# A change to a kernel

A Trainium2 kernel in raw Bass. Each change is traced through the code before it is run; then its result is given, and at the end why.

## The inputs

From the reference program:

~~~python
kernel_name = 'mk_seq_postln_d1_jaxref_r4_40f791'
~~~

The reference program's inputs, by name, type and shape:

~~~text
L0_attn_hidden_states: float32 [16, 512, 256]
L0_attn_Wq: float32 [256, 256]
L0_attn_bq: float32 [256]
L0_attn_Wk: float32 [256, 256]
L0_attn_bk: float32 [256]
L0_attn_Wv: float32 [256, 256]
L0_attn_bv: float32 [256]
L0_attn_Wo: float32 [256, 256]
L0_attn_bo: float32 [256]
L0_ffn_w_gate: float32 [704, 256]
L0_ffn_w_up: float32 [704, 256]
L0_ffn_w_down: float32 [256, 704]
~~~

## The kernel

This version passes the check below. Parts that the changes do not touch are left out, as marked.

~~~python
from contextlib import ExitStack
import concourse.bass as bass
from concourse import mybir
F32 = mybir.dt.float32
F32R = mybir.dt.float32r
BF16 = mybir.dt.bfloat16
U16 = mybir.dt.uint16
U32 = mybir.dt.uint32
I32 = mybir.dt.int32
ALU = mybir.AluOpType
ACT = mybir.ActivationFunctionType
AX_X = mybir.AxisListType.X
P = 128
T = 4
HD = 16
BLK = 16
FEPS = 1e-6
LN_EPS = 1e-5
TINY = 1e-12
SHY = 1.0 + 2.0 ** -22
NEWTON = 3
LN_OPS = 4 + 3 * NEWTON
def need(eng, sem, count):
    if not (isinstance(count, int) and count <= 0):
        eng.wait_ge(sem, count)
def layer_kernel(nc, x_tok, x_feat, Wq, bq, Wk, bk, Wv, bv, Wo, bo, w_ffn, I, out):
    D, TOK = x_feat.shape
    NT = TOK // P
    NS = NT // T
    KC = D // P
    HB = P // HD
    NH = D // HD
    NW = w_ffn.shape[0]
    IC = NW // 3
    IP = IC * P
    DC = IC // KC
    HALF = I // 2
    NB = I // BLK
    XB = D // BLK
    with ExitStack() as ctx:
        def sb(name, shape, dt=F32):
            return ctx.enter_context(nc.sbuf_tensor(name, shape, dt))
        def sem(name):
            return ctx.enter_context(nc.semaphore(name))
# ... lines 45 to 53 left out
        ident = sb("ident", [P, P])
        mask = sb("mask", [P, KC, P])
        qkv_hi = sb("qkv_hi", [P, KC, 3 * D], F32R)
        qkv_lo = sb("qkv_lo", [P, KC, 3 * D], F32R)
        bias_f = sb("bias_f", [P, 3 * D])
        bias_r = sb("bias_r", [P, 3 * D], F32R)
        ones_r = sb("ones_r", [P, P], F32R)
        wo = sb("wo", [P, KC, D])
        bo_b = sb("bo_b", [P, D])
        wf_hi = sb("wf_hi", [P, KC, NW * P], F32R)
        wf_lo = sb("wf_lo", [P, KC, NW * P], F32R)
        SCRATCH = 14400
        scratch = sb("scratch", [P, SCRATCH])
        taken = [0]
        rounded = sb("rounded", [P, 20 * KC * P], F32R)
        taken_r = [0]
        def cube_r(a, b):
            at = taken_r[0]
            taken_r[0] = at + a * b
            return rounded[:, at:at + a * b].rearrange("p (a b) -> p a b", a=a)
        def part(words, dt=F32):
            at = taken[0]
            taken[0] = at + words
            assert taken[0] <= SCRATCH
            view = scratch[:, at:at + words]
            return view if dt == F32 else view.bitcast(dt)
        def cube(a, b):
            return part(a * b).rearrange("p (a b) -> p a b", a=a)
        w_qkv = part(KC * 3 * D).rearrange("p (c n) -> p c n", c=KC)
        w_raw = part(D)
        w_xn = part(D)
        w_bf = part(D // 2, BF16)
        w_mg = part(D // 2, BF16)
        w_c = part(D // 2, BF16)
        w_g = part(D // 2, BF16)
        w_q = part(D)
        w_mx, w_sc, w_s2, w_inv = (part(XB) for _ in range(4))
        xt_raw = [cube(KC, P) for _ in range(T)]
        xt_hi = [cube_r(KC, P) for _ in range(T)]
        xt_lo = [cube_r(KC, P) for _ in range(T)]
        x_in = [part(D) for _ in range(T)]
        x_bo = [part(D) for _ in range(T)]
        qt_hi = [cube_r(KC, P) for _ in range(T)]
        qt_lo = [cube_r(KC, P) for _ in range(T)]
        c_hi = cube_r(KC, D)
        c_lo = cube_r(KC, D)
        prob = [part(2 * D) for _ in range(2)]
        feat = [part(2 * D) for _ in range(2)]
        v_sb = [part(D) for _ in range(2)]
        hmax = [part(2 * NH) for _ in range(2)]
        hsum = [part(2 * NH) for _ in range(2)]
        hrec = [part(2 * NH) for _ in range(2)]
        kv_m = cube(KC, P)
        taken[0] = taken_r[0] = 0
        xqt_hi = [cube_r(KC, P) for _ in range(2)]
        xqt_lo = [cube_r(KC, P) for _ in range(2)]
        hqt_hi = [cube_r(IC, P) for _ in range(2)]
        hqt_lo = [cube_r(IC, P) for _ in range(2)]
        gated = [part(HALF) for _ in range(2)]
        hid = [part(I) for _ in range(2)]
        hxn = [part(I) for _ in range(2)]
        hbf = [part(I // 2, BF16) for _ in range(2)]
        hmg = [part(I // 2, BF16) for _ in range(2)]
        hc = [part(I // 2, BF16) for _ in range(2)]
        hg = [part(I // 2, BF16) for _ in range(2)]
        hq = [part(IP) for _ in range(2)]
        bmx, bsc, bs2, binv = ([part(NB) for _ in range(2)] for _ in range(4))
        e_xn = [part(2 * D) for _ in range(2)]
        e_bf, e_mg, e_c, e_g = ([part(D, BF16) for _ in range(2)] for _ in range(4))
        e_mx, e_sc, e_s2, e_inv = ([part(2 * XB) for _ in range(2)] for _ in range(4))
        xq = part(T * D)
        o_t = [part(D) for _ in range(T)]
        bank = [ctx.enter_context(nc.psum_tensor(f"bank{k}", [P, 512], F32)) for k in range(6)]
        wide = ctx.enter_context(nc.psum_tensor("wide", [P, 1024], F32))
        pqk, pv = bank[0:2], bank[2:4]
        pqt, pkv = bank[4], bank[5]
        pc, po = wide[:, 0:512], wide[:, 512:1024]
        pg, pu = [bank[0], bank[2]], [bank[1], bank[3]]
        pxt, pd = bank[4], bank[5]
        ld_qkv, ld_bias, ld_wo, st_out = sem("ld_qkv"), sem("ld_bias"), sem("ld_wo"), [sem(f"st_out{k}") for k in range(T)]
        ld_w = sem("ld_w")
        ld_xt = [sem(f"ld_xt{k}") for k in range(T)]
        ld_x = [sem(f"ld_x{k}") for k in range(T)]
        consts, pads = sem("consts"), sem("pads")
        wq_hi_s, wq_lo_s, bias_s = sem("wq_hi_s"), sem("wq_lo_s"), sem("bias_s")
        w_max, w_s2s, w_invs, w_scs, w_xns, w_bfs, w_ands, w_mgs, w_cs, w_gs, w_qs, w_t, w_his, w_los = (
            sem(f"w_{k}") for k in "max s2 inv sc xn bf and mg c g q t hi lo".split())
        a_xhi, a_xlo, a_xbo, a_qk, a_qkv, a_max, a_sub, a_exp, a_v, a_sum, a_eps, a_rec, a_feat = (
            sem(f"a_{k}") for k in "xhi xlo xbo qk qkv max sub exp v sum eps rec feat".split())
        a_post, a_qhi, a_qlo, a_kvm, a_c, a_chi, a_clo, a_out, a_res, a_sm, a_nm, a_sq, a_ln, a_x1 = (
            sem(f"a_{k}") for k in "post qhi qlo kvm c chi clo out res sm nm sq ln x1".split())
# ... lines 145 to 152 left out
        block = ctx.enter_context(nc.Block())
        A_FROM, A_LOOP, A_TO = -1, (4, NS - 1), NS + 4
        B_FROM, B_LOOP, B_TO = -2, (4, NS - 2), NS + 3
        def live(i, t, ahead=0):
            return not isinstance(i, int) or 0 <= T * i + t + ahead < NT
        def live_seq(i, ahead=0, count=NS):
            return not isinstance(i, int) or 0 <= i + ahead < count
        def pair(i, t, ahead):
            return 2 * i + (t + ahead) // 2, (t + ahead) // 2 % 2
        def run(eng, first, loop, end, steps):
            for i in range(first, loop[0]):
                steps(i)
            with eng.Fori(loop[0], loop[1]) as i:
                steps(i)
            for i in range(loop[1], end):
                steps(i)
        def rows(m):
            return bass.ds(m * D, D)
        def heads(ap):
            return ap.rearrange("p (h d) -> p h d", d=HD)
        def blocks(ap):
            return ap.rearrange("p (b e) -> p b e", e=BLK)
        def over(ap, n, e=BLK):
            return ap.unsqueeze(2).broadcast_to((P, n, e))
        @block.sync
        def _(sp):
            for k, w in enumerate((Wq, Wk, Wv)):
                sp.dma_start(w_qkv[:, :, k * D:(k + 1) * D],
                             w.rearrange("(c p) n -> p c n", p=P)).then_inc(ld_qkv, 16)
            for k, b in enumerate((bq, bk, bv)):
                for row in (0, 32):
                    sp.dma_start(bias_f[row:row + 1, k * D:(k + 1) * D],
                                 b.rearrange("(a n) -> a n", a=1)).then_inc(ld_bias, 16)
            sp.dma_start(wo[:, :, :], Wo.rearrange("(c p) n -> p c n", p=P)).then_inc(ld_wo, 16)
            sp.dma_start(bo_b[:, :], bo.rearrange("(a n) -> a n", a=1).broadcast_to((P, D))).then_inc(ld_wo, 16)
            def loads(i):
                for t in range(T):
                    m = T * i + t
                    if live(i, t):
                        need(sp, a_xhi, m - T + 1)
                        need(sp, a_xlo, m - T + 1)
                        sp.dma_start(xt_raw[t],
                                     x_feat.rearrange("(c p) n -> p c n", p=P)[:, :, bass.ds(m * P, P)]
                                     ).then_inc(ld_xt[t], 16)
                    if live(i, t, -6):
                        s = (t - 6) % T
                        need(sp, a_xbo, m - 6 - T + 1)
                        sp.dma_start(x_in[s], x_tok[bass.ds((m - 6) * P, P), :]).then_inc(ld_x[s], 16)
            run(sp, 0, A_LOOP, NS + 3, loads)
            def stores(i):
                for t in range(T):
                    m = T * i + t
                    sp.wait_ge(y_o, m + 1)
                    sp.dma_start(out[bass.ds(m * P, P), :], o_t[t]).then_inc(st_out[t], 16)
            with sp.Fori(0, NS) as i:
                stores(i)
            for t in range(T):
                sp.wait_ge(st_out[t], 16 * NS)
        @block.gpsimd
        def _(pool):
# ... lines 213 to 223 left out
            pool.affine_select(out=band, in_=band, compare_op=ALU.is_ge, fill=0.0, base=0,
                               pattern=[[0, KC], [-HD, HB], [0, HD]], channel_multiplier=1).then_inc(consts, 1)
            pool.wait_ge(consts, 4)
            pool.affine_select(out=band, in_=band, compare_op=ALU.is_ge, fill=0.0, base=HD - 1,
                               pattern=[[0, KC], [HD, HB], [0, HD]], channel_multiplier=-1).then_inc(consts, 1)
            pool.wait_ge(ld_wo, 32)
            def attention(i):
                for t in range(T):
                    m = T * i + t
                    if live(i, t, -2):
                        b = t % 2
                        need(pool, a_rec, m - 1)
                        need(pool, a_post, m - 3)
                        pool.tensor_tensor(heads(feat[b]), heads(prob[b]), over(hrec[b], 2 * NH, HD),
                                           ALU.mult).then_inc(a_feat, 1)
                    if live(i, t, 2):
                        s = (t + 2) % T
                        need(pool, a_xhi, m + 3)
                        need(pool, a_qkv, m + 2 - T + 1)
                        pool.tensor_tensor(xt_lo[s], xt_raw[s], xt_hi[s].bitcast(F32),
                                           ALU.subtract).then_inc(a_xlo, 1)
                    if live(i, t, -6):
                        s = (t - 6) % T
                        need(pool, ld_x[s], 16 * (i - 1 if t >= 2 else i - 2) + 16)
                        need(pool, a_res, m - 6 - T + 1)
                        pool.tensor_tensor(x_bo[s], x_in[s], bo_b[:, :], ALU.add).then_inc(a_xbo, 1)
                    if t == 1 and live_seq(i, 0, NW):
                        need(pool, w_invs, i + 1)
                        need(pool, w_cs, i)
                        need(pool, w_bfs, i)
                        pool.tensor_tensor(blocks(w_xn), blocks(w_raw), over(w_inv, XB), ALU.mult).then_inc(w_xns, 1)
                    if t == 3 and live_seq(i, 0, NW):
                        need(pool, w_t, i)
                        need(pool, w_scs, i + 1)
                        need(pool, w_gs, i + 1)
                        pool.tensor_tensor(blocks(w_q), blocks(w_g), over(w_sc, XB), ALU.mult).then_inc(w_qs, 1)
            run(pool, A_FROM, A_LOOP, A_TO, attention)
            pool.wait_ge(a_feat, NT)
            pool.wait_ge(a_post, NT)
            pool.wait_ge(a_kvm, NS)
            pool.wait_ge(a_res, NT)
            pool.wait_ge(w_t, NW)
            pool.memset(hq[0][:, I:IP], 0.0)
            pool.memset(hq[1][:, I:IP], 0.0).then_inc(pads, 1)
            def ffn(i):
                for t in range(T):
                    m = T * i + t
                    b, b1 = t % 2, (t + 1) % 2
                    if live(i, t, -2):
                        need(pool, h_xn, m - 1)
                        need(pool, h_g, m - 3)
                        need(pool, h_mg, m - 1)
                        pool.tensor_tensor(hc[b], hxn[b], hmg[b], ALU.add).then_inc(h_c, 1)
                    if live(i, t, 2):
                        s = (t + 2) % T
                        p, e = pair(i, t, 2)
                        half = slice(t % 2 * D, (t % 2 + 1) * D)
                        scales = slice(t % 2 * XB, (t % 2 + 1) * XB)
                        need(pool, e_gs, p + 1)
                        need(pool, x_t, m + 2 - T + 1)
                        need(pool, e_scs, p + 1)
                        pool.tensor_tensor(blocks(xq[:, s * D:(s + 1) * D]), blocks(e_g[e][:, half]),
                                           over(e_sc[e][:, scales], XB), ALU.mult).then_inc(x_q, 1)
                    if live(i, t, -1):
                        need(pool, h_q, m - 2)
                        need(pool, h_c, m - 2)
                        need(pool, h_bf, m - 2)
                        need(pool, h_inv, m)
                        pool.tensor_tensor(blocks(hxn[b1]), blocks(hid[b1]), over(binv[b1], NB),
                                           ALU.mult).then_inc(h_xn, 1)
                        pool.tensor_scalar(bsc[b1], bmx[b1], 1.0 / 6.0, TINY, ALU.mult, ALU.max).then_inc(h_sc, 1)
                    if live(i, t, -2):
                        need(pool, h_sc, m - 1)
                        need(pool, h_t, m - 3)
                        need(pool, h_g, m - 1)
                        pool.tensor_tensor(blocks(hq[b][:, 0:I]), blocks(hg[b]), over(bsc[b], NB),
                                           ALU.mult).then_inc(h_q, 1)
                    if t % 2 and live(i, t, 5):
                        p, e = pair(i, t, 5)
                        need(pool, e_invs, p + 1)
                        need(pool, e_cs, p - 1)
                        need(pool, e_bfs, p - 1)
                        pool.tensor_tensor(blocks(e_xn[e]), blocks(res[:, bass.ds(p * 2 * D, 2 * D)]),
                                           over(e_inv[e], 2 * XB), ALU.mult).then_inc(e_xns, 1)
            run(pool, B_FROM, B_LOOP, B_TO, ffn)
        @block.scalar
        def _(act):
            act.wait_ge(ld_qkv, 48)
            act.activation(qkv_hi[:, :, :], w_qkv, ACT.Copy).then_inc(wq_hi_s, 1)
            def row_sums(n, norm, ready, sm):
                at = bass.ds(n + norm * NT, 1)
                need(act, sm, n)
                need(act, ready, n + 1)
                act.activation(dump[:, 0, :], res[:, rows(n)], ACT.Copy, accum_out=row_sum[:, at]).then_inc(sm, 1)
            def minus_mean(n, norm, sm, nm):
                at = bass.ds(n + norm * NT, 1)
                need(act, sm, n + 1)
                act.activation(row_nm[:, at], row_sum[:, at], ACT.Copy, scale=-1.0 / D).then_inc(nm, 1)
            def squares(n, norm, nm, sq):
                at = bass.ds(n + norm * NT, 1)
                need(act, sq, n)
                need(act, nm, n + 1)
                act.activation(dump[:, 1, :], res[:, rows(n)], ACT.Square, bias=row_nm[:, at],
                               accum_out=row_sq[:, at]).then_inc(sq, 1)
            def normalise(n, dst, ln, count, done):
                need(act, ln, count)
                act.activation(dst, res[:, rows(n)], ACT.Identity, bias=nbias[:, bass.ds(n, 1)],
                               scale=rstd[:, bass.ds(n, 1)]).then_inc(done, 1)
            def attention(i):
                for t in range(T):
                    m = T * i + t
                    b1 = (t - 1) % 2
                    if live(i, t, -1):
                        need(act, a_sub, m)
                        act.activation(prob[b1], prob[b1], ACT.Exp).then_inc(a_exp, 1)
                    if live(i, t, -1):
                        need(act, a_qkv, m)
                        need(act, a_post, m - 2)
                        act.activation(v_sb[b1], pv[b1][:, 0:D], ACT.Copy).then_inc(a_v, 1)
                    if t == 2 and live_seq(i, 0, NW):
                        need(act, w_mgs, i)
                        need(act, w_xns, i + 1)
                        act.activation(w_bf, w_xn, ACT.Copy).then_inc(w_bfs, 1)
                    if t == 2 and live_seq(i, 1, NW):
                        need(act, w_max, i + 1)
                        need(act, w_xns, i + 1)
                        act.dma_start(w_raw, w_ffn.rearrange("j p n -> (j p) n")[bass.ds((i + 1) * P, P), :]
                                      ).then_inc(ld_w, 16)
                    if live(i, t, 2):
                        s = (t + 2) % T
                        need(act, ld_xt[s], 16 * (i + 1 if t >= 2 else i) + 16)
                        need(act, a_qkv, m + 2 - T + 1)
                        act.activation(xt_hi[s], xt_raw[s], ACT.Copy).then_inc(a_xhi, 1)
                    if live(i, t, -3):
                        s = (t - 3) % T
                        need(act, a_post, m - 2)
                        need(act, a_out, m - 3 - T + 1)
                        act.activation(qt_hi[s], pqt[:, 0:KC * P].rearrange("p (c n) -> p c n", c=KC),
                                       ACT.Copy).then_inc(a_qhi, 1)
                    if t == 2 and live_seq(i, -1):
                        need(act, a_c, i)
                        need(act, a_out, T * (i - 1))
                        act.activation(c_hi[:, :, :], pc.rearrange("p (c n) -> p c n", c=KC),
                                       ACT.Copy).then_inc(a_chi, 1)
                    if t == 0 and live_seq(i, -1, NW):
                        need(act, w_t, i)
                        act.activation(wf_hi[:, :, bass.ds((i - 1) * P, P)],
                                       pc[:, 0:D].rearrange("p (c n) -> p c n", c=KC), ACT.Copy).then_inc(w_his, 1)
                    if live(i, t, -8):
                        row_sums(m - 8, 0, a_res, a_sm)
                    if live(i, t, -9):
                        minus_mean(m - 9, 0, a_sm, a_nm)
                    if live(i, t, -10):
                        squares(m - 10, 0, a_nm, a_sq)
                    if live(i, t, -16):
                        normalise(m - 16, res[:, rows(m - 16)], a_ln, LN_OPS * (i - 3), a_x1)
            run(act, A_FROM, A_LOOP, A_TO, attention)
            def ffn(i):
                for t in range(T):
                    m = T * i + t
                    b, b1 = t % 2, (t + 1) % 2
                    if live(i, t, -1):
                        need(act, gu_b, m)
                        need(act, h_b, m - 1)
                        act.activation(gated[1], pg[1][:, 0:HALF], ACT.Silu).then_inc(si_b, 1)
# ... lines 389 to 414 left out
                    if live(i, t, -1):
                        need(act, h_xn, m)
                        need(act, h_mg, m - 2)
                        act.activation(hbf[b1], hxn[b1], ACT.Copy).then_inc(h_bf, 1)
                    if live(i, t, -5):
                        minus_mean(m - 5, 1, y_sm, y_nm)
            act.wait_ge(a_feat, NT)
            act.wait_ge(a_post, NT)
            act.wait_ge(a_res, NT)
            run(act, B_FROM, B_LOOP, B_TO, ffn)
        @block.vector
        def _(dve):
            dve.wait_ge(consts, 5)
            dve.wait_ge(wq_hi_s, 1)
            dve.tensor_tensor(qkv_lo[:, :, :], w_qkv, qkv_hi[:, :, :].bitcast(F32), ALU.subtract).then_inc(wq_lo_s, 1)
# ... lines 430 to 436 left out
            def layer_norm(k, seq, norm, done, sq):
                at = bass.ds(seq * T, T)
                stat = bass.ds(seq * T + norm * NT, T)
                y = rstd[:, at]
                if k == 0:
                    need(dve, done, seq * LN_OPS)
                    need(dve, sq, T * (seq + 1))
                    op = dve.tensor_scalar(ln_v[:, :], row_sq[:, stat], 1.0 / D, LN_EPS, ALU.mult, ALU.add)
                else:
                    dve.wait_ge(done, seq * LN_OPS + k)
                    if k == 1:
                        op = dve.tensor_scalar(ln_h[:, :], ln_v[:, :].bitcast(U32), 1, None,
# ... lines 449 to 458 left out
                    else:
                        op = dve.scalar_tensor_tensor(y, ln_u[:, :], 1.5, y, ALU.add, ALU.mult)
                op.then_inc(done, 1)
            def attention(i):
                for t in range(T):
                    m = T * i + t
                    b, b1 = t % 2, (t - 1) % 2
                    def ln(k):
                        if t >= 2 and live_seq(i, -3):
                            k += 7 if t == 3 else 0
                            if k < LN_OPS:
                                layer_norm(k, i - 3, 0, a_ln, a_sq)
# ... lines 471 to 542 left out
                    if t == 2 and live_seq(i, 0, NW):
                        need(dve, w_mgs, i + 1)
                        need(dve, w_gs, i)
                        dve.tensor_tensor(w_c, w_xn, w_mg, ALU.add).then_inc(w_cs, 1)
                    if t == 0 and live_seq(i, -1, NW):
                        need(dve, w_his, i)
                        dve.tensor_tensor(wf_lo[:, :, bass.ds((i - 1) * P, P)],
                                          pc[:, 0:D].rearrange("p (c n) -> p c n", c=KC),
                                          wf_hi[:, :, bass.ds((i - 1) * P, P)].bitcast(F32),
                                          ALU.subtract).then_inc(w_los, 1)
                    if t == 2 and live_seq(i, -1):
                        need(dve, a_chi, i)
                        need(dve, a_out, T * (i - 1))
                        dve.tensor_tensor(c_lo[:, :, :], pc.rearrange("p (c n) -> p c n", c=KC),
                                          c_hi[:, :, :].bitcast(F32), ALU.subtract).then_inc(a_clo, 1)
                    ln(6)
            run(dve, A_FROM, A_LOOP, A_TO, attention)
            def ffn(i):
                for t in range(T):
                    m = T * i + t
                    b, b1 = t % 2, (t + 1) % 2
                    even, odd = t % 2 == 0, t % 2 == 1
                    def ln(k):
                        if t >= 2 and live_seq(i, -2):
                            k += 7 if t == 3 else 0
                            if k < LN_OPS:
                                layer_norm(k, i - 2, 1, y_ln, y_sq)
# ... lines 570 to 670 left out
                    if live(i, t, -1):
                        need(dve, h_and, m)
                        need(dve, h_c, m - 2)
                        need(dve, h_g, m - 2)
                        dve.tensor_scalar(hmg[b1], hbf[b1], 1.0, 96.0, ALU.max, ALU.mult).then_inc(h_mg, 1)
            run(dve, B_FROM, B_LOOP, B_TO, ffn)
        @block.tensor
        def _(pe):
            def three(dst, x_hi_ap, x_lo_ap, w_hi_ap, w_lo_ap, chunks, first=True):
                terms = [(x, w, c) for c in range(chunks)
                         for x, w in ((x_hi_ap, w_hi_ap), (x_hi_ap, w_lo_ap), (x_lo_ap, w_hi_ap))]
                for n, (x, w, c) in enumerate(terms):
                    last = pe.matmul(dst, x(c), w(c), start=first and n == 0, stop=n == len(terms) - 1)
                return last
            pe.wait_ge(consts, 3)
            pe.wait_ge(wq_lo_s, 1)
            pe.wait_ge(bias_s, 3)
            pe.wait_ge(ld_wo, 32)
            def qkv(dst, t, lo, hi):
                pe.matmul(dst, ones_r[:, :], bias_r[:, lo:hi], start=True, stop=False)
                return three(dst, lambda c: xt_hi[t][:, c, :], lambda c: xt_lo[t][:, c, :],
                             lambda c: qkv_hi[:, c, lo:hi], lambda c: qkv_lo[:, c, lo:hi], KC, first=False)
            def attention(i):
                for t in range(T):
                    m = T * i + t
                    b = t % 2
                    if live(i, t):
                        need(pe, a_xlo, m + 1)
                        need(pe, a_sub, m - 1)
                        qkv(pqk[b][:, :], t, 0, 2 * D).then_inc(a_qk, 1)
                    if live(i, t, -7):
                        s = (t - 7) % T
                        need(pe, a_qlo, m - 6)
                        need(pe, a_clo, i - 1 if t < 3 else i)
                        need(pe, a_res, m - 7)
                        three(po[:, 0:D], lambda c: qt_hi[s][:, c, :], lambda c: qt_lo[s][:, c, :],
                              lambda c: c_hi[:, c, :], lambda c: c_lo[:, c, :], KC).then_inc(a_out, 1)
                    if t == 0 and live_seq(i, -1, NW):
                        need(pe, w_qs, i)
                        need(pe, a_clo, min(i - 2, NS) if isinstance(i, int) else i - 2)
                        for c in range(KC):
                            last = pe.transpose(pc[:, c * P:(c + 1) * P], w_q[:, c * P:(c + 1) * P], ident[:, :])
                        last.then_inc(w_t, 1)
                    if t == 2 and live_seq(i, -1):
                        need(pe, a_kvm, i)
# ... lines 716 to 723 left out
                    if live(i, t, -2):
# ... lines 725 to 732 left out
                        for c in range(KC):
                            last = pe.matmul(pkv[:, c * P:(c + 1) * P], v_sb[b][:, c * P:(c + 1) * P],
                                             feat[b][:, D + c * P:D + (c + 1) * P],
                                             start=s == 0 and c == 0, stop=s == T - 1, skip_group_check=True)
                        last.then_inc(a_post, 1)
            run(pe, A_FROM, A_LOOP, A_TO, attention)
            pe.wait_ge(a_res, NT)
            pe.wait_ge(a_clo, NS)
            pe.wait_ge(a_sub, NT)
            pe.wait_ge(a_v, NT)
            pe.wait_ge(a_qlo, NT)
            pe.wait_ge(w_los, NW)
            pe.wait_ge(pads, 1)
            def gate_up(h, b):
                for dst, at in ((pg[h], 0), (pu[h], IP)):
                    cols = slice(at + h * HALF, at + (h + 1) * HALF)
                    last = three(dst[:, 0:HALF], lambda c: xqt_hi[b][:, c, :], lambda c: xqt_lo[b][:, c, :],
                                 lambda c: wf_hi[:, c, cols], lambda c: wf_lo[:, c, cols], KC)
                return last
            def down(w):
                return lambda k: w[:, k // DC, 2 * IP + (k % DC) * D:2 * IP + (k % DC + 1) * D]
            def ffn(i):
                for t in range(T):
                    m = T * i + t
                    b, b1 = t % 2, (t + 1) % 2
                    if live(i, t):
                        need(pe, x_lo, m + 1)
                        need(pe, h_a, m)
                        gate_up(0, b).then_inc(gu_a, 1)
                    if live(i, t, -3):
                        need(pe, h_q, m - 2)
                        need(pe, h_lo, m - 3)
                        for c in range(IC):
                            last = pe.transpose(wide[:, c * P:(c + 1) * P], hq[b1][:, c * P:(c + 1) * P], ident[:, :])
                        last.then_inc(h_t, 1)
                    if live(i, t, 1):
                        s = (t + 1) % T
                        need(pe, x_q, m + 2)
                        need(pe, x_lo, m + 1)
                        for c in range(KC):
                            last = pe.transpose(pxt[:, c * P:(c + 1) * P],
                                                xq[:, s * D + c * P:s * D + (c + 1) * P], ident[:, :])
                        last.then_inc(x_t, 1)
                    if live(i, t, -4):
                        need(pe, h_lo, m - 3)
                        need(pe, y_s, m - 4)
                        three(pd[:, 0:D], lambda c: hqt_hi[b][:, c, :], lambda c: hqt_lo[b][:, c, :],
                              down(wf_hi), down(wf_lo), IC).then_inc(d_s, 1)
                    if live(i, t):
                        need(pe, h_b, m)
                        gate_up(1, b).then_inc(gu_b, 1)
            run(pe, B_FROM, B_LOOP, B_TO, ffn)
_ATTN = [f"L0_attn_{n}" for n in ("Wq", "bq", "Wk", "bk", "Wv", "bv", "Wo", "bo")]
def ffn_pieces(np, gate, up, down):
    hidden, width = gate.shape
# ... lines 788 to 793 left out
def kernel(**inputs):
# ... lines 795 to 805 left out
    args = [nc.dram_tensor(n, a.shape, mybir.dt.from_np(a.dtype), kind="ExternalInput").ap()
            for n, a in arrays.items()]
    out = nc.dram_tensor("out", tokens.shape, F32, kind="ExternalOutput").ap()
# ... lines 809 to 812 left out
~~~

## The check

Each version is built for the chip and then run in the instruction-level simulator with its race detector on. The run must end, and the outputs must be finite and agree with the reference within bounds. A version can fail by a data race, a semaphore race, a deadlock, NaN or inf, wrong values, a read of memory that it has not written, or a refusal by the build. The simulator fills memory that was never written with NaN and refuses most reads of bytes that still belong to an earlier tile.

## Change 1, to the kernel above

~~~diff
--- before.py
+++ after.py
@@ -55,14 +55,13 @@
         mask = sb("mask", [P, KC, P])
         qkv_hi = sb("qkv_hi", [P, KC, 3 * D], F32R)
         qkv_lo = sb("qkv_lo", [P, KC, 3 * D], F32R)
-        bias_f = sb("bias_f", [P, 3 * D])
         bias_r = sb("bias_r", [P, 3 * D], F32R)
         ones_r = sb("ones_r", [P, P], F32R)
         wo = sb("wo", [P, KC, D])
         bo_b = sb("bo_b", [P, D])
         wf_hi = sb("wf_hi", [P, KC, NW * P], F32R)
         wf_lo = sb("wf_lo", [P, KC, NW * P], F32R)
-        SCRATCH = 14400
+        SCRATCH = 15552
         scratch = sb("scratch", [P, SCRATCH])
         taken = [0]
         rounded = sb("rounded", [P, 20 * KC * P], F32R)
@@ -80,49 +79,52 @@
         def cube(a, b):
             return part(a * b).rearrange("p (a b) -> p a b", a=a)
         w_qkv = part(KC * 3 * D).rearrange("p (c n) -> p c n", c=KC)
-        w_raw = part(D)
-        w_xn = part(D)
-        w_bf = part(D // 2, BF16)
-        w_mg = part(D // 2, BF16)
-        w_c = part(D // 2, BF16)
-        w_g = part(D // 2, BF16)
-        w_q = part(D)
-        w_mx, w_sc, w_s2, w_inv = (part(XB) for _ in range(4))
         xt_raw = [cube(KC, P) for _ in range(T)]
+        bias_f = scratch[:, taken[0]:taken[0] + 3 * D]
+        prob = [part(2 * D) for _ in range(2)]
+        feat = [part(2 * D) for _ in range(2)]
+        v_sb = [part(D) for _ in range(2)]
+        hmax, hsum, hrec = ([part(2 * NH) for _ in range(2)] for _ in range(3))
+        kv_m = cube(KC, P)
+        until_post = taken[0]
+        x_in = [part(D) for _ in range(T)]
+        until_x_in = taken[0]
+        x_bo = [part(D) for _ in range(T)]
+        until_x_bo = taken[0]
         xt_hi = [cube_r(KC, P) for _ in range(T)]
         xt_lo = [cube_r(KC, P) for _ in range(T)]
-        x_in = [part(D) for _ in range(T)]
-        x_bo = [part(D) for _ in range(T)]
         qt_hi = [cube_r(KC, P) for _ in range(T)]
         qt_lo = [cube_r(KC, P) for _ in range(T)]
         c_hi = cube_r(KC, D)
         c_lo = cube_r(KC, D)
-        prob = [part(2 * D) for _ in range(2)]
-        feat = [part(2 * D) for _ in range(2)]
-        v_sb = [part(D) for _ in range(2)]
-        hmax = [part(2 * NH) for _ in range(2)]
-        hsum = [part(2 * NH) for _ in range(2)]
-        hrec = [part(2 * NH) for _ in range(2)]
-        kv_m = cube(KC, P)
+        w_raw = part(D)
+        w_xn = part(D)
+        w_bf, w_mg, w_c, w_g = (part(D // 2, BF16) for _ in range(4))
+        w_q = part(D)
+        w_mx, w_sc, w_s2, w_inv = (part(XB) for _ in range(4))
+        e_xn = [part(2 * D) for _ in range(2)]
+        e_bf, e_mg, e_c, e_g = ([part(D, BF16) for _ in range(2)] for _ in range(4))
+        e_mx, e_sc, e_s2, e_inv = ([part(2 * XB) for _ in range(2)] for _ in range(4))
+        xq = part(T * D)
+        hc = [part(I // 2, BF16) for _ in range(2)]
+        hq = [part(IP) for _ in range(2)]
         taken[0] = taken_r[0] = 0
         xqt_hi = [cube_r(KC, P) for _ in range(2)]
         xqt_lo = [cube_r(KC, P) for _ in range(2)]
         hqt_hi = [cube_r(IC, P) for _ in range(2)]
         hqt_lo = [cube_r(IC, P) for _ in range(2)]
+        assert taken_r[0] <= 16 * KC * P
         gated = [part(HALF) for _ in range(2)]
-        hid = [part(I) for _ in range(2)]
-        hxn = [part(I) for _ in range(2)]
-        hbf = [part(I // 2, BF16) for _ in range(2)]
-        hmg = [part(I // 2, BF16) for _ in range(2)]
-        hc = [part(I // 2, BF16) for _ in range(2)]
+        hid, hxn = ([part(I) for _ in range(2)] for _ in range(2))
+        hbf, hmg = ([part(I // 2, BF16) for _ in range(2)] for _ in range(2))
+        bmx, bsc, bs2, binv = ([part(NB) for _ in range(2)] for _ in range(4))
+        assert taken[0] <= until_post
+        taken[0] = until_post
+        o_t = [part(D) for _ in range(T)]
+        assert taken[0] <= until_x_in
+        taken[0] = until_x_in
         hg = [part(I // 2, BF16) for _ in range(2)]
-        hq = [part(IP) for _ in range(2)]
-        bmx, bsc, bs2, binv = ([part(NB) for _ in range(2)] for _ in range(4))
-        e_xn = [part(2 * D) for _ in range(2)]
-        e_bf, e_mg, e_c, e_g = ([part(D, BF16) for _ in range(2)] for _ in range(4))
-        e_mx, e_sc, e_s2, e_inv = ([part(2 * XB) for _ in range(2)] for _ in range(4))
-        xq = part(T * D)
-        o_t = [part(D) for _ in range(T)]
+        assert taken[0] <= until_x_bo
         bank = [ctx.enter_context(nc.psum_tensor(f"bank{k}", [P, 512], F32)) for k in range(6)]
         wide = ctx.enter_context(nc.psum_tensor("wide", [P, 1024], F32))
         pqk, pv = bank[0:2], bank[2:4]
@@ -134,7 +136,7 @@
         ld_w = sem("ld_w")
         ld_xt = [sem(f"ld_xt{k}") for k in range(T)]
         ld_x = [sem(f"ld_x{k}") for k in range(T)]
-        consts, pads = sem("consts"), sem("pads")
+        consts = sem("consts")
         wq_hi_s, wq_lo_s, bias_s = sem("wq_hi_s"), sem("wq_lo_s"), sem("bias_s")
         w_max, w_s2s, w_invs, w_scs, w_xns, w_bfs, w_ands, w_mgs, w_cs, w_gs, w_qs, w_t, w_his, w_los = (
             sem(f"w_{k}") for k in "max s2 inv sc xn bf and mg c g q t hi lo".split())
@@ -153,19 +155,31 @@
         block = ctx.enter_context(nc.Block())
         A_FROM, A_LOOP, A_TO = -1, (4, NS - 1), NS + 4
         B_FROM, B_LOOP, B_TO = -2, (4, NS - 2), NS + 3
+        JOIN = NS + 1
         def live(i, t, ahead=0):
             return not isinstance(i, int) or 0 <= T * i + t + ahead < NT
         def live_seq(i, ahead=0, count=NS):
             return not isinstance(i, int) or 0 <= i + ahead < count
         def pair(i, t, ahead):
             return 2 * i + (t + ahead) // 2, (t + ahead) // 2 % 2
-        def run(eng, first, loop, end, steps):
-            for i in range(first, loop[0]):
-                steps(i)
-            with eng.Fori(loop[0], loop[1]) as i:
-                steps(i)
-            for i in range(loop[1], end):
-                steps(i)
+        def run(eng, attention, ffn):
+            for i in range(A_FROM, A_LOOP[0]):
+                attention(i)
+            with eng.Fori(*A_LOOP) as i:
+                attention(i)
+            for i in range(A_LOOP[1], A_TO):
+                for t in range(T):
+                    attention(i, [t])
+                    if i - JOIN >= B_FROM:
+                        ffn(i - JOIN, [t])
+            for i in range(A_TO - JOIN, B_LOOP[0]):
+                ffn(i)
+            with eng.Fori(*B_LOOP) as i:
+                ffn(i)
+            for i in range(B_LOOP[1], B_TO):
+                ffn(i)
+        def w_bank(i):
+            return pkv if isinstance(i, int) and i > NS else pc
         def rows(m):
             return bass.ds(m * D, D)
         def heads(ap):
@@ -179,12 +193,6 @@
             for k, w in enumerate((Wq, Wk, Wv)):
                 sp.dma_start(w_qkv[:, :, k * D:(k + 1) * D],
                              w.rearrange("(c p) n -> p c n", p=P)).then_inc(ld_qkv, 16)
-            for k, b in enumerate((bq, bk, bv)):
-                for row in (0, 32):
-                    sp.dma_start(bias_f[row:row + 1, k * D:(k + 1) * D],
-                                 b.rearrange("(a n) -> a n", a=1)).then_inc(ld_bias, 16)
-            sp.dma_start(wo[:, :, :], Wo.rearrange("(c p) n -> p c n", p=P)).then_inc(ld_wo, 16)
-            sp.dma_start(bo_b[:, :], bo.rearrange("(a n) -> a n", a=1).broadcast_to((P, D))).then_inc(ld_wo, 16)
             def loads(i):
                 for t in range(T):
                     m = T * i + t
@@ -198,7 +206,15 @@
                         s = (t - 6) % T
                         need(sp, a_xbo, m - 6 - T + 1)
                         sp.dma_start(x_in[s], x_tok[bass.ds((m - 6) * P, P), :]).then_inc(ld_x[s], 16)
-            run(sp, 0, A_LOOP, NS + 3, loads)
+            loads(0)
+            sp.dma_start(wo[:, :, :], Wo.rearrange("(c p) n -> p c n", p=P)).then_inc(ld_wo, 16)
+            sp.dma_start(bo_b[:, :], bo.rearrange("(a n) -> a n", a=1).broadcast_to((P, D))).then_inc(ld_wo, 16)
+            for i in range(1, A_LOOP[0]):
+                loads(i)
+            with sp.Fori(*A_LOOP) as i:
+                loads(i)
+            for i in range(A_LOOP[1], NS + 2):
+                loads(i)
             def stores(i):
                 for t in range(T):
                     m = T * i + t
@@ -226,9 +242,10 @@
             pool.wait_ge(consts, 4)
             pool.affine_select(out=band, in_=band, compare_op=ALU.is_ge, fill=0.0, base=HD - 1,
                                pattern=[[0, KC], [HD, HB], [0, HD]], channel_multiplier=-1).then_inc(consts, 1)
-            pool.wait_ge(ld_wo, 32)
-            def attention(i):
-                for t in range(T):
+            pool.memset(hq[0][:, I:IP], 0.0)
+            pool.memset(hq[1][:, I:IP], 0.0).then_inc(consts, 1)
+            def attention(i, steps=range(T)):
+                for t in steps:
                     m = T * i + t
                     if live(i, t, -2):
                         b = t % 2
@@ -244,6 +261,8 @@
                                            ALU.subtract).then_inc(a_xlo, 1)
                     if live(i, t, -6):
                         s = (t - 6) % T
+                        if isinstance(i, int) and i < A_LOOP[0]:
+                            pool.wait_ge(ld_wo, 32)
                         need(pool, ld_x[s], 16 * (i - 1 if t >= 2 else i - 2) + 16)
                         need(pool, a_res, m - 6 - T + 1)
                         pool.tensor_tensor(x_bo[s], x_in[s], bo_b[:, :], ALU.add).then_inc(a_xbo, 1)
@@ -257,18 +276,14 @@
                         need(pool, w_scs, i + 1)
                         need(pool, w_gs, i + 1)
                         pool.tensor_tensor(blocks(w_q), blocks(w_g), over(w_sc, XB), ALU.mult).then_inc(w_qs, 1)
-            run(pool, A_FROM, A_LOOP, A_TO, attention)
-            pool.wait_ge(a_feat, NT)
-            pool.wait_ge(a_post, NT)
-            pool.wait_ge(a_kvm, NS)
-            pool.wait_ge(a_res, NT)
-            pool.wait_ge(w_t, NW)
-            pool.memset(hq[0][:, I:IP], 0.0)
-            pool.memset(hq[1][:, I:IP], 0.0).then_inc(pads, 1)
-            def ffn(i):
-                for t in range(T):
+            def ffn(i, steps=range(T)):
+                for t in steps:
                     m = T * i + t
                     b, b1 = t % 2, (t + 1) % 2
+                    if isinstance(i, int) and (i, t) == (0, 0):
+                        pool.wait_ge(a_feat, NT)
+                        pool.wait_ge(a_post, NT)
+                        pool.wait_ge(a_c, NS)
                     if live(i, t, -2):
                         need(pool, h_xn, m - 1)
                         need(pool, h_g, m - 3)
@@ -305,14 +320,21 @@
                         need(pool, e_bfs, p - 1)
                         pool.tensor_tensor(blocks(e_xn[e]), blocks(res[:, bass.ds(p * 2 * D, 2 * D)]),
                                            over(e_inv[e], 2 * XB), ALU.mult).then_inc(e_xns, 1)
-            run(pool, B_FROM, B_LOOP, B_TO, ffn)
+            run(pool, attention, ffn)
         @block.scalar
         def _(act):
+            for k, b in enumerate((bq, bk, bv)):
+                for row in (0, 32):
+                    act.dma_start(bias_f[row:row + 1, k * D:(k + 1) * D],
+                                  b.rearrange("(a n) -> a n", a=1)).then_inc(ld_bias, 16)
+            act.dma_start(w_raw, w_ffn[0, :, :]).then_inc(ld_w, 16)
             act.wait_ge(ld_qkv, 48)
             act.activation(qkv_hi[:, :, :], w_qkv, ACT.Copy).then_inc(wq_hi_s, 1)
             def row_sums(n, norm, ready, sm):
                 at = bass.ds(n + norm * NT, 1)
                 need(act, sm, n)
+                if norm == 1 and isinstance(n, int) and n == 0:
+                    act.wait_ge(a_sm, NT)
                 need(act, ready, n + 1)
                 act.activation(dump[:, 0, :], res[:, rows(n)], ACT.Copy, accum_out=row_sum[:, at]).then_inc(sm, 1)
             def minus_mean(n, norm, sm, nm):
@@ -322,6 +344,8 @@
             def squares(n, norm, nm, sq):
                 at = bass.ds(n + norm * NT, 1)
                 need(act, sq, n)
+                if norm == 1 and isinstance(n, int) and n == 0:
+                    act.wait_ge(a_sq, NT)
                 need(act, nm, n + 1)
                 act.activation(dump[:, 1, :], res[:, rows(n)], ACT.Square, bias=row_nm[:, at],
                                accum_out=row_sq[:, at]).then_inc(sq, 1)
@@ -329,8 +353,8 @@
                 need(act, ln, count)
                 act.activation(dst, res[:, rows(n)], ACT.Identity, bias=nbias[:, bass.ds(n, 1)],
                                scale=rstd[:, bass.ds(n, 1)]).then_inc(done, 1)
-            def attention(i):
-                for t in range(T):
+            def attention(i, steps=range(T)):
+                for t in steps:
                     m = T * i + t
                     b1 = (t - 1) % 2
                     if live(i, t, -1):
@@ -344,7 +368,7 @@
                         need(act, w_mgs, i)
                         need(act, w_xns, i + 1)
                         act.activation(w_bf, w_xn, ACT.Copy).then_inc(w_bfs, 1)
-                    if t == 2 and live_seq(i, 1, NW):
+                    if t == 2 and live_seq(i) and live_seq(i, 1, NW):
                         need(act, w_max, i + 1)
                         need(act, w_xns, i + 1)
                         act.dma_start(w_raw, w_ffn.rearrange("j p n -> (j p) n")[bass.ds((i + 1) * P, P), :]
@@ -368,7 +392,7 @@
                     if t == 0 and live_seq(i, -1, NW):
                         need(act, w_t, i)
                         act.activation(wf_hi[:, :, bass.ds((i - 1) * P, P)],
-                                       pc[:, 0:D].rearrange("p (c n) -> p c n", c=KC), ACT.Copy).then_inc(w_his, 1)
+                                       w_bank(i)[:, 0:D].rearrange("p (c n) -> p c n", c=KC), ACT.Copy).then_inc(w_his, 1)
                     if live(i, t, -8):
                         row_sums(m - 8, 0, a_res, a_sm)
                     if live(i, t, -9):
@@ -377,11 +401,20 @@
                         squares(m - 10, 0, a_nm, a_sq)
                     if live(i, t, -16):
                         normalise(m - 16, res[:, rows(m - 16)], a_ln, LN_OPS * (i - 3), a_x1)
-            run(act, A_FROM, A_LOOP, A_TO, attention)
-            def ffn(i):
-                for t in range(T):
+            def ffn(i, steps=range(T)):
+                for t in steps:
                     m = T * i + t
                     b, b1 = t % 2, (t + 1) % 2
+                    if isinstance(i, int) and (i, t) == (-1, 3):
+                        act.wait_ge(a_qkv, NT)
+                        act.wait_ge(a_xlo, NT)
+                    if isinstance(i, int) and (i, t) == (0, 0):
+                        act.wait_ge(a_feat, NT)
+                        act.wait_ge(a_post, NT)
+                        act.wait_ge(a_c, NS)
+                    if isinstance(i, int) and (i, t) == (0, 3):
+                        act.wait_ge(a_out, NT)
+                        act.wait_ge(a_qlo, NT)
                     if live(i, t, -1):
                         need(act, gu_b, m)
                         need(act, h_b, m - 1)
@@ -418,10 +451,7 @@
                         act.activation(hbf[b1], hxn[b1], ACT.Copy).then_inc(h_bf, 1)
                     if live(i, t, -5):
                         minus_mean(m - 5, 1, y_sm, y_nm)
-            act.wait_ge(a_feat, NT)
-            act.wait_ge(a_post, NT)
-            act.wait_ge(a_res, NT)
-            run(act, B_FROM, B_LOOP, B_TO, ffn)
+            run(act, attention, ffn)
         @block.vector
         def _(dve):
             dve.wait_ge(consts, 5)
@@ -440,6 +470,9 @@
                 y = rstd[:, at]
                 if k == 0:
                     need(dve, done, seq * LN_OPS)
+                    if norm == 1 and isinstance(seq, int) and seq == 0:
+                        dve.wait_ge(a_ln, NS * LN_OPS)
+                        dve.wait_ge(a_x1, NT)
                     need(dve, sq, T * (seq + 1))
                     op = dve.tensor_scalar(ln_v[:, :], row_sq[:, stat], 1.0 / D, LN_EPS, ALU.mult, ALU.add)
                 else:
@@ -459,8 +492,8 @@
                     else:
                         op = dve.scalar_tensor_tensor(y, ln_u[:, :], 1.5, y, ALU.add, ALU.mult)
                 op.then_inc(done, 1)
-            def attention(i):
-                for t in range(T):
+            def attention(i, steps=range(T)):
+                for t in steps:
                     m = T * i + t
                     b, b1 = t % 2, (t - 1) % 2
                     def ln(k):
@@ -547,7 +580,7 @@
                     if t == 0 and live_seq(i, -1, NW):
                         need(dve, w_his, i)
                         dve.tensor_tensor(wf_lo[:, :, bass.ds((i - 1) * P, P)],
-                                          pc[:, 0:D].rearrange("p (c n) -> p c n", c=KC),
+                                          w_bank(i)[:, 0:D].rearrange("p (c n) -> p c n", c=KC),
                                           wf_hi[:, :, bass.ds((i - 1) * P, P)].bitcast(F32),
                                           ALU.subtract).then_inc(w_los, 1)
                     if t == 2 and live_seq(i, -1):
@@ -556,11 +589,21 @@
                         dve.tensor_tensor(c_lo[:, :, :], pc.rearrange("p (c n) -> p c n", c=KC),
                                           c_hi[:, :, :].bitcast(F32), ALU.subtract).then_inc(a_clo, 1)
                     ln(6)
-            run(dve, A_FROM, A_LOOP, A_TO, attention)
-            def ffn(i):
-                for t in range(T):
+            def ffn(i, steps=range(T)):
+                for t in steps:
                     m = T * i + t
                     b, b1 = t % 2, (t + 1) % 2
+                    if isinstance(i, int) and (i, t) == (-1, 3):
+                        dve.wait_ge(a_qkv, NT)
+                        dve.wait_ge(a_xlo, NT)
+                    if isinstance(i, int) and (i, t) == (0, 0):
+                        dve.wait_ge(a_feat, NT)
+                        dve.wait_ge(a_post, NT)
+                        dve.wait_ge(a_c, NS)
+                    if isinstance(i, int) and (i, t) == (0, 3):
+                        dve.wait_ge(a_out, NT)
+                    if isinstance(i, int) and (i, t) == (0, 2):
+                        dve.wait_ge(a_res, NT)
                     even, odd = t % 2 == 0, t % 2 == 1
                     def ln(k):
                         if t >= 2 and live_seq(i, -2):
@@ -673,7 +716,7 @@
                         need(dve, h_c, m - 2)
                         need(dve, h_g, m - 2)
                         dve.tensor_scalar(hmg[b1], hbf[b1], 1.0, 96.0, ALU.max, ALU.mult).then_inc(h_mg, 1)
-            run(dve, B_FROM, B_LOOP, B_TO, ffn)
+            run(dve, attention, ffn)
         @block.tensor
         def _(pe):
             def three(dst, x_hi_ap, x_lo_ap, w_hi_ap, w_lo_ap, chunks, first=True):
@@ -690,26 +733,30 @@
                 pe.matmul(dst, ones_r[:, :], bias_r[:, lo:hi], start=True, stop=False)
                 return three(dst, lambda c: xt_hi[t][:, c, :], lambda c: xt_lo[t][:, c, :],
                              lambda c: qkv_hi[:, c, lo:hi], lambda c: qkv_lo[:, c, lo:hi], KC, first=False)
-            def attention(i):
-                for t in range(T):
+            def attention(i, steps=range(T)):
+                for t in steps:
                     m = T * i + t
                     b = t % 2
-                    if live(i, t):
-                        need(pe, a_xlo, m + 1)
-                        need(pe, a_sub, m - 1)
-                        qkv(pqk[b][:, :], t, 0, 2 * D).then_inc(a_qk, 1)
-                    if live(i, t, -7):
+                    def out_step():
                         s = (t - 7) % T
                         need(pe, a_qlo, m - 6)
                         need(pe, a_clo, i - 1 if t < 3 else i)
                         need(pe, a_res, m - 7)
                         three(po[:, 0:D], lambda c: qt_hi[s][:, c, :], lambda c: qt_lo[s][:, c, :],
                               lambda c: c_hi[:, c, :], lambda c: c_lo[:, c, :], KC).then_inc(a_out, 1)
+                    if t < 3 and live(i, t, -7):
+                        out_step()
+                    if live(i, t):
+                        need(pe, a_xlo, m + 1)
+                        need(pe, a_sub, m - 1)
+                        qkv(pqk[b][:, :], t, 0, 2 * D).then_inc(a_qk, 1)
+                    if t == 3 and live(i, t, -7):
+                        out_step()
                     if t == 0 and live_seq(i, -1, NW):
                         need(pe, w_qs, i)
                         need(pe, a_clo, min(i - 2, NS) if isinstance(i, int) else i - 2)
                         for c in range(KC):
-                            last = pe.transpose(pc[:, c * P:(c + 1) * P], w_q[:, c * P:(c + 1) * P], ident[:, :])
+                            last = pe.transpose(w_bank(i)[:, c * P:(c + 1) * P], w_q[:, c * P:(c + 1) * P], ident[:, :])
                         last.then_inc(w_t, 1)
                     if t == 2 and live_seq(i, -1):
                         need(pe, a_kvm, i)
@@ -735,14 +782,6 @@
                                              feat[b][:, D + c * P:D + (c + 1) * P],
                                              start=s == 0 and c == 0, stop=s == T - 1, skip_group_check=True)
                         last.then_inc(a_post, 1)
-            run(pe, A_FROM, A_LOOP, A_TO, attention)
-            pe.wait_ge(a_res, NT)
-            pe.wait_ge(a_clo, NS)
-            pe.wait_ge(a_sub, NT)
-            pe.wait_ge(a_v, NT)
-            pe.wait_ge(a_qlo, NT)
-            pe.wait_ge(w_los, NW)
-            pe.wait_ge(pads, 1)
             def gate_up(h, b):
                 for dst, at in ((pg[h], 0), (pu[h], IP)):
                     cols = slice(at + h * HALF, at + (h + 1) * HALF)
@@ -751,10 +790,23 @@
                 return last
             def down(w):
                 return lambda k: w[:, k // DC, 2 * IP + (k % DC) * D:2 * IP + (k % DC + 1) * D]
-            def ffn(i):
-                for t in range(T):
+            def ffn(i, steps=range(T)):
+                for t in steps:
                     m = T * i + t
                     b, b1 = t % 2, (t + 1) % 2
+                    if isinstance(i, int) and (i, t) == (-1, 3):
+                        pe.wait_ge(a_qlo, NT)
+                    if isinstance(i, int) and (i, t) == (0, 0):
+                        pe.wait_ge(a_sub, NT)
+                        pe.wait_ge(a_v, NT)
+                        pe.wait_ge(w_los, 2 * IC)
+                    if isinstance(i, int) and (i, t) == (0, 3):
+                        pe.wait_ge(a_res, NT)
+                        pe.wait_ge(a_clo, NS)
+                        pe.wait_ge(w_los, NS)
+                        pe.wait_ge(consts, 6)
+                    if isinstance(i, int) and (i, t) == (1, 0):
+                        pe.wait_ge(w_los, NW)
                     if live(i, t):
                         need(pe, x_lo, m + 1)
                         need(pe, h_a, m)
@@ -781,7 +833,7 @@
                     if live(i, t):
                         need(pe, h_b, m)
                         gate_up(1, b).then_inc(gu_b, 1)
-            run(pe, B_FROM, B_LOOP, B_TO, ffn)
+            run(pe, attention, ffn)
 _ATTN = [f"L0_attn_{n}" for n in ("Wq", "bq", "Wk", "bk", "Wv", "bv", "Wo", "bo")]
 def ffn_pieces(np, gate, up, down):
     hidden, width = gate.shape
~~~

### Trace

1. The diff, in order.
- Buffers: `bias_f` becomes a view over `prob`. Scratch grows to 15552 words. The weight, `e_*`, `xq`, `hc` and `hq` parts get private space. FFN parts alias up to `until_post`, `o_t` takes `x_in`, `hg` takes `x_bo`.
- Semaphores: `pads` goes, and `consts` reaches 6.
- `run` interleaves the attention tail with the FFN head at `JOIN = NS + 1`. `w_bank` picks `pkv` for late weights.
- sync: the bias loads leave, and the `wo`/`bo_b` loads come after `loads(0)`.
- gpsimd: memsets move up, the `ld_wo` wait moves, the joint wait moves to ffn (0,0).
- scalar: bias and first `w_raw` DMAs, and joint waits on `a_sm`, `a_sq`, `a_qkv`, `a_feat`, `a_out`.
- vector: waits on `a_ln`, `a_x1`, and per-step waits.
- tensor: `out_step` goes first for t<3, and waits are split over ffn steps.

2. Sizes. `pqk` is 512 wide, so D=256 and KC=2. Candidate values are IC=6, I=704, NW=18. Scratch: 1536+1024+1024+1024+512+192+256=5568 (`until_post`), 6592, 7616, then 1344 of weights gives 8960, 4352 of `e_*` and `xq` gives 13312, `hc` 704 and `hq` 1536 give 15552. This fits exactly. FFN low part: 704+2816+1408+352=5280, below 5568. `o_t` fills 5568 to 6592, and `hg` ends at 7296, below 7616. Rounded: 1024+3072=4096, the asserted bound. The full SBUF total needs `res`, whose declaration is left out; net growth is 1.5 KiB.

3. Does `prob` overwrite `bias_f` early? `prob` is first written from `pqk`, whose matmul follows `pe.wait_ge(bias_s, 3)`. The lines that make `bias_r` are left out; what is printed orders it.

4. First `w_raw`: the preamble DMA replaces the one at i=-1, and `live_seq(i)` drops the old one, so `ld_w` counts are the same: 16 for row 0, 32 after i=0. `w_raw` is private space.

5. `ld_wo`: gpsimd waits 32 before `x_bo` while i<4, which covers the first `bo_b` read at i=1, t=2. Sync issues those loads after `loads(0)`, whose needs are at most 0. Tensor's own wait on `ld_wo` is met. `loads` to NS+1 covers tile NT-1, at m=NT+5.

6. Memset of `hq` pads: `consts` reaches 6 and vector waits for 5. The increments are ordered by gpsimd's own stream, and `hq` is not aliased. Tensor waits `consts` 6 at (0,3), before its first `hq` read.

7. Joint steps, writing NS=16 and NT=64 for concreteness. Attention 15..19 goes with ffn -2..2. `pxt` (bank4, `pqt`) is first written at (-1,3), step 67, after `a_qlo` 64, produced at step 66. `xqt` over `xt_hi`/`xt_lo` follows `a_qkv` and `a_xlo`. Gate banks 0-3 follow `a_sub` and `a_v`. `wide` at (0,3) follows `a_res`, `a_clo` and `w_los` 16. `hqt` over `qt_*` follows `a_out`, plus `a_qlo` on scalar.

8. Does late weight work collide with `pd`? i=17 and 18 use `pkv`. Tensor passed `a_kvm` 16 at (16,2), so reads of `pkv` are over. `pd` is first written at ffn (1,0), after `w_los` NW, and the last `w_los` comes from vector's attention(18,0). For the second transpose into `pkv`, tensor waits `w_qs` 18, which needs `w_gs` 18, a later vector instruction than `w_los` 17. The Trainium skill's PSUM page calls VectorE's queue strict FIFO, so this holds.

9. Low-region aliases: `hid`, `hxn`, `hbf`, `hmg` and `bmx` to `binv` sit on `w_qkv`, `xt_raw`, `prob`, `feat`, `v_sb` and `h*`. Each writer waits `a_feat`, `a_post` and `a_c` at (0,0). `hg` at (0,2) follows `a_res` NT, which vector itself reaches if it handles tile m-7 at step 70; those lines are left out.

10. `out_step` first: it needs `a_clo` i-1 for t<3, made at (i-1,2), and `a_res` m-7, made by the step before if vector handles tile m-7. For t=3 the old order stays.

11. Does the new wait `dve.wait_ge(a_x1, NT)` find its producer in time? `layer_norm(0, 0, 1, ...)` is called when `t >= 2 and live_seq(i, -2)` with seq i-2=0: ffn i=2, t=2. That is vector's slot after attention(NS+3, 2), step 78. `a_ln` NS*LN_OPS is finished at i=NS+2.

12. `a_x1` reaches NT at `normalise(m - 16, ...)` with m-16=63, so m=79: scalar's attention(NS+3, 3). That call lies behind all of scalar's ffn(2, 2), by `attention(i, [t])` then `ffn(i - JOIN, [t])`. So vector at (2,2) waits on something scalar reaches only after finishing its own (2,2). This holds for any NS.

13. Does scalar's ffn(2,2), m=10, need vector's (2,2)? Its printed end is `need(act, h_xn, m)`, i.e. 10. Gpsimd issues that increment after `need(pool, h_inv, m)`, i.e. 10, the inverse scale of tile 9. Tile 9's second half is gated by scalar at this same step (`gu_b` 10, `gated[1]`, `si_b`), so `h_b` 10 and then `h_inv` 10 must come from vector in step 10 or later.

14. Where is `ln(0)` relative to `h_inv` 10 in vector's step? Those lines are left out. The printed tail, `hmg`, has no `ln` after it, and seven calls `ln(0)`..`ln(6)` must fit in t=2 before it. If `ln(0)` stands before the instruction that increments `h_inv`, the cycle closes: vector waits for `a_x1` 64, scalar for `h_xn` 10, gpsimd for `h_inv` 10, which is vector's later instruction. If `ln(0)` stands after it, scalar passes and no cycle forms through this path. The chain second half, maximum, scale, inverse has dependent steps, with `ln` calls as the likely fillers between them.

15. The dump waits: norm 1 tile 0 waits `a_sm` and `a_sq` NT. Those are produced at steps 71 and 73, while norm 1 starts about m=4 or 5, step 72 or later. `squares` of tile 0 comes after `minus_mean` at m=5 (step 73), with attention first in each slot. Reachable.

16. Weighing: aliases and banks close by printed waits, the riskiest being `pkv` against `pd`, closed by `pe.wait_ge(w_los, NW)`. What stays open is the wait on `a_x1`, placed one step before its producer, with scalar needing vector's work of that same step. The forecast is a hang at joint step (NS+3, 2), conditional on the unseen place of `ln(0)`.

Verdict before the run: it deadlocks (chance of passing: 42 in 100).

### Result

The version deadlocked.

~~~text
DeadlockException: Deadlock detected!
simulate(): machine quiescent with 20 timeline(s) still parked — deadlock:
  The program has branches, so an instruction said to be still to come may never run.
  Core 0: DVE is stuck at I-3914 (EventSemaphore, just before kernel.py:514): ld_w (Sem107) is 272 and must be >= 288. Everything found on this core that adds to it has run; ACT I-1833 (DMACopy, kernel.py:374) is the 
~~~

## Trying a fix

The printed part of the message leaves DVE waiting for `ld_w` 288 with 272 reached and all found ACT increments run; its end is cut. 288 is 18 loads of 16, so `NW` is at least 18; 272 is 17. The scalar preamble loads row 0. The loop then issues row `i + 1` under `live_seq(i) and live_seq(i, 1, NW)`. The new `live_seq(i)` takes the default `count=NS`, so it ends the loads at i = `NS - 1`, row `NS`. With `NS` 16, as step 7 assumed, that makes 1 + 16 = 17; row 17, due at i = 16, is never loaded. Step 4 took the counts as unchanged. The repair must drop only i = -1, already replaced by the preamble, hence the bound `NW`. The other printed weight guards already name `NW`.

~~~diff
--- before.py
+++ after.py
@@ -369,5 +369,5 @@
                         need(act, w_xns, i + 1)
                         act.activation(w_bf, w_xn, ACT.Copy).then_inc(w_bfs, 1)
-                    if t == 2 and live_seq(i) and live_seq(i, 1, NW):
+                    if t == 2 and live_seq(i, 0, NW) and live_seq(i, 1, NW):
                         need(act, w_max, i + 1)
                         need(act, w_xns, i + 1)
~~~

The loop now issues rows 1 to `NW - 1`, and with the preamble `ld_w` reaches 16 * `NW`, which is 288. The added load waits `w_max` and `w_xns` 17, both due before it, and writes private `w_raw`. No size changes. The first hang hid the rest of the joint steps: the `a_x1` wait of steps 12 to 14 may still close a cycle, depending on the likely place of `ln(0)` in left-out lines. That keeps the chance near even. Chance of passing: 52 in 100.

The patched version deadlocked.

~~~text
DeadlockException: Deadlock detected!
simulate(): machine quiescent with 44 timeline(s) still parked — deadlock:
  core 0 I-2215: parked on DeviceAcquire { device: Engine { engine: Activation, component: WAIT_STAGE }, role: OTHER, parts: DeviceParts { mask: 65535, mode: 0 } }
  core 0 I-2215: parked on SemWait { wait: SyncWait { sync_type: semaphore, id: 196, ant_name: Some("b_y"), wait_mode: sem_ge_imm, wait_value: Some(6), wait_reg: None }, receive_overhead_ns: 8 }
  core 0 I-2217: parked on DeviceAcquire { device: Engine { engine: Activation, component: WAIT_STAGE }, role: OTHER, parts: DeviceParts { mask: 65535, mode: 0 } }
  core 0 I-4440: parked on SemWait { wait: SyncWait { sync_type: semaphore, id: 160, ant_name: Some("a_x1"), wait_mode: sem_ge_imm, wait_value: Some(64), wait_reg: None }, receive_overhead_ns: 11 }
[cut]
~~~

### A second try, on top of the first

The first fault is gone: no `ld_w` wait shows in the printed part, though the message is cut. A fault that it hid now shows, the cycle of steps 11 and 12. I-4440 waits for `a_x1` 64, which is `NT` in `layer_norm` at `seq == 0`, vector's ffn(2, 2). Count 64 comes from `normalise(m - 16, ...)` at m = 79, scalar's attention(`NS + 3`, 3), after its ffn(2, 2). Activation is parked before that on `b_y` 6, likely the count of a residual that vector forms after `ln(0)`. So the link differs from the `h_xn` path of step 13. Sequence 0 writes `rstd` of tiles 0 to 3 only. The repair must ask there for a count already within reach, and for `NT` one sequence later, before any slot of the last sequence is rewritten.

~~~diff
--- before.py
+++ after.py
@@ -473,4 +473,6 @@
                     if norm == 1 and isinstance(seq, int) and seq == 0:
                         dve.wait_ge(a_ln, NS * LN_OPS)
+                        dve.wait_ge(a_x1, NT - T)
+                    if norm == 1 and isinstance(seq, int) and seq == 1:
                         dve.wait_ge(a_x1, NT)
                     need(dve, sq, T * (seq + 1))
~~~

`a_x1` reaches `NT - T` = 60 at m = 75, scalar's attention(18, 3), ahead of the joint step where vector hung. It covers the readers of every sequence but the last. The wait for 64 moves to ffn(3, 2), after the joint part, where scalar has no attention left to reach. No sizes change. What remains is a race or wrong value that the hang hid, in the left-out lines or the new aliases; the printed waits close those examined. Chance of passing: 68 in 100.

The patched version passed the check.

The run confirms both repairs together, in the simulator and not on a chip; no run tested the `a_x1` hunk without the `ld_w` one. The patch cures both faults, though 60 at sequence 0 orders more than the four `rstd` slots need. "The repair must ask" for `NT` "one sequence later" is too strong: of the sequences, only `NS - 1` rewrites tiles 60 to 63. The reading of `b_y` guessed at left-out lines.

## Why change 1 failed

Two rules decide the case, both from the code's arithmetic and order. A wait needs enough increments to reach its count; before the change, i = -1 to 16 issued all 18 loads. And a wait must not ask for a count whose producer stands, in another engine's order, behind work that needs what the waiting engine does after the wait. Before the change the whole attention part preceded ffn on each engine, so no ffn work stood ahead of the last `normalise` of norm 0.

A chip would hang on either: nothing supplies the last 16 in the first, and the second is a cycle between in-order engines, whose link through `b_y` lies in left-out lines. The Trainium skill's page on debugging hangs lists unsatisfiable semaphore waits as a cause.

The trace in hindsight. The verdict of a deadlock was right, but the first hang had a cause that the trace missed. Step 4 had the deciding lines and closed them falsely: "so `ld_w` counts are the same". They agree through the first loads and not in total. Step 16 is false for that run in "a hang at joint step (NS+3, 2)": vector stopped earlier, for want of the 18th load.

Once that load was restored, the second run did hang on the `a_x1` wait that steps 11 and 12 had named. The link that the message shows is scalar's wait on `b_y`, not the `h_xn` path of step 13, and step 14 rested on left-out lines, as it said. The patched version has that wait ask for `NT - T` at sequence 0.

Step 7 is loose on one alias: with the printed sizes `xqt_*` fills only the four `xt_hi` cubes, and `hqt_*` covers `xt_lo` as well as `qt_*`.

To carry over. When a prefetch's first load moves to a preamble and its loop guard is tightened, count all increments to the last trip against the last wait, and check which default bound a helper such as `live_seq` applies. When two phases are interleaved, check that no joining wait asks for a count whose producer stands behind work that depends on what the waiter does after the wait.
